# A change to a kernel

A Trainium2 kernel in raw Bass. Each change is traced through the code before it is run; then its result is given, and at the end why.

## The inputs

The reference program's inputs, by name, type and shape:

~~~text
x: float32 [2, 128, 512]
ctx_1024: float32 [2, 2048, 512]
mask_BxS2_bk0: bool [2, 2048]
L0_xattn_g1: float32 [512]
L0_xattn_b1: float32 [512]
L0_xattn_g2: float32 [512]
L0_xattn_b2: float32 [512]
L0_xattn_Wq: float32 [512, 1024]
L0_xattn_Wkv: float32 [512, 2048]
L0_xattn_Wout: float32 [1024, 512]
L0_attn_qw: float32 [512, 512]
L0_attn_kw: float32 [512, 512]
L0_attn_vw: float32 [512, 512]
L0_attn_ow: float32 [512, 512]
L0_ffn_Wg: float32 [512, 2048]
L0_ffn_bg: float32 [2048]
L0_ffn_Wu: float32 [512, 2048]
L0_ffn_bu: float32 [2048]
L0_ffn_Wd: float32 [2048, 512]
L0_ffn_bd: float32 [512]
L0_ffn_Wq: float32 [512, 512]
L0_ffn_keys: float32 [4, 64, 2, 64]
L0_ffn_down_embed: float32 [2048, 512]
L0_ffn_up_embed: float32 [2048, 512]
~~~

## The kernel

This version passes the check below. Parts that the changes do not touch are left out, as marked.

~~~python
from contextlib import ExitStack
import numpy as np
import concourse.bass as bass
from concourse import mybir
F32 = mybir.dt.float32
F32R = mybir.dt.float32r
U8 = mybir.dt.uint8
U32 = mybir.dt.uint32
ALU = mybir.AluOpType
ACT = mybir.ActivationFunctionType
AX = mybir.AxisListType
P = 128
EPS = 1e-5
HI, LO = 0, 1
def perceiver_layer(nc, x, ctx1024, mask, g1, b1, g2, b2, Wq, Wkv, Wout, qw, kw, vw, ow,
                    Wg, bg, Wu, bu, Wd, bd, fWq, keys, down, up, rope_cos, rope_sin, causal, select, out):
    B, L, D = x.shape
    N = ctx1024.shape[1]
    KD = D // P
# ... lines 20 to 22 left out
    CW = 512
    NT = CW // P
    ROUNDS = N // CW
# ... lines 26 to 29 left out
    XSC = DH ** -0.5
    SH, SD = 16, D // 16
    SSC = SD ** -0.5
    BIG = 1e30
    T2 = B * L
    F = Wg.shape[1]
    NEXP = down.shape[0]
    NK = 64
    RH = 4
    ETS = NEXP // P
    assert (B, L, D, N, F, NEXP) == (2, 128, 512, 2048, 2048, 2048)
    with ExitStack() as stack:
        def sb(name, shape, dt=F32):
            return stack.enter_context(nc.sbuf_tensor(name, shape, dt))
        def sem(name):
            return stack.enter_context(nc.semaphore(name))
        W = sb("W", [P, 16384], F32R)
        with nc.sbuf_tensor("QA", [P, 8192], F32R) as QA:
            pass
        with nc.sbuf_tensor("OTA", [P, 4096], F32R) as OTA:
# ... lines 50 to 55 stand in the diff
        work = sb("work", [P, 2048])
        xst = sb("xst", [P, CW])
        PT = sb("PT", [P, 2, 2, CW], F32R)
        O = sb("O", [P, B, INNER])
        xres = sb("xres", [P, B, D])
        ident = sb("ident", [P, P])
        vrow = sb("vrow", [48, P])
        vec = sb("vec", [P, 48])
        hbg = sb("hbg", [P, 16])
        mraw = sb("mraw", [P, CW], U8)
        st = sb("st", [P, 4, 6])
        mv = sb("mv", [P, 4, 2])
        rstd = sb("rstd", [P, 4])
        half = sb("half", [P, 4])
        mold = sb("mold", [P, B, H])
        mcur = sb("mcur", [P, 2, HG])
# ... lines 72 to 75 left out
        lsum = sb("lsum", [P, B, H])
        small = sb("small", [P, 64])
        pS = stack.enter_context(nc.psum_tensor("pS", [P, 2, 512], F32))
        pJ = stack.enter_context(nc.psum_tensor("pJ", [P, 2, 512], F32))
        pT = stack.enter_context(nc.psum_tensor("pT", [P, 2, 512], F32))
        pV = stack.enter_context(nc.psum_tensor("pV", [P, 512], F32))
        pX = stack.enter_context(nc.psum_tensor("pX", [P, 512], F32))
        WKV = W[:, :].rearrange("p (s k n) -> p s k n", s=2, k=KD)
        WQ = KV[:, :].rearrange("p (s k n) -> p s k n", s=2, k=KD)
        QT = QA[:, :].rearrange("p (s h t) -> p s h t", s=2, h=H)
        XT = XA[:, :].rearrange("p (c s k n) -> p c s k n", c=2, s=2, k=KD)
        KT = KV[:, 0:4096].rearrange("p (c s j n) -> p c s j n", c=2, s=2, j=2)
        VT = KV[:, 4096:8192].rearrange("p (c s t n) -> p c s t n", c=2, s=2, t=NT)
        SP = work[:, 0:1024].rearrange("p (c n) -> p c n", c=2)
        MB = work[:, 1024:2048].rearrange("p (c n) -> p c n", c=2)
        pVh = pV[:, :].rearrange("p (h s e) -> p h s e", h=HG, s=2)
# ... lines 92 to 101 stand in the diff
        s_mb = sem("s_mb")
        s_qk = sem("s_qk"); s_ttr = sem("s_ttr"); s_negm = sem("s_negm"); s_exp = sem("s_exp")
        s_proj = sem("s_proj"); s_kvh = sem("s_kvh"); s_kvl = sem("s_kvl")
        s_tr = sem("s_tr"); s_pth = sem("s_pth"); s_ptl = sem("s_ptl"); s_pv = sem("s_pv")
        s_dmt = sem("s_dmt"); s_dm = sem("s_dm"); s_alpha = sem("s_alpha"); s_lt = sem("s_lt"); s_osc = sem("s_osc"); s_ohalf = sem("s_ohalf"); s_oadd = sem("s_oadd")
        d_w = [sem(f"d_w{i}") for i in range(4)]; d_key = sem("d_key"); d_rope = sem("d_rope"); d_sel = sem("d_sel"); d_out = sem("d_out"); d_bd = sem("d_bd"); d_down = [sem("d_down0"), sem("d_down1")]; s_eh = sem("s_eh"); s_el = sem("s_el")
        s_whi = sem("s_whi"); s_wlo = sem("s_wlo"); s_wuse = sem("s_wuse")
        s_src = sem("s_src")
        s_tt = sem("s_tt"); s_th = sem("s_th"); s_tl = sem("s_tl")
        s_dve = sem("s_dve"); s_ln = sem("s_ln"); s_pn = sem("s_pn")
        s_y = sem("s_y"); s_qkv = sem("s_qkv"); s_mx = sem("s_mx")
        s_vh = sem("s_vh"); s_vl = sem("s_vl"); s_rope = sem("s_rope"); s_kz = sem("s_kz")
        s_sc = sem("s_sc"); s_sm = sem("s_sm"); s_se = sem("s_se"); s_pt2 = sem("s_pt2"); s_p2h = sem("s_p2h"); s_p2l = sem("s_p2l"); s_pv2 = sem("s_pv2")
        s_kt = sem("s_kt"); s_kh = sem("s_kh"); s_kl = sem("s_kl"); s_q2 = sem("s_q2"); s_q2h = sem("s_q2h"); s_q2l = sem("s_q2l"); s_sim = sem("s_sim")
        s_gu = sem("s_gu"); s_ge = sem("s_ge"); s_gur = sem("s_gur"); s_a = sem("s_a"); s_ah = sem("s_ah"); s_al = sem("s_al"); s_mo = sem("s_mo")
        s_dve2 = sem("s_dve2"); s_tk = sem("s_tk"); s_tke = sem("s_tke"); s_gn = sem("s_gn"); s_pl = sem("s_pl"); s_simc = sem("s_simc"); s_gt = sem("s_gt"); s_gh = sem("s_gh"); s_gl = sem("s_gl")
        s_selr = sem("s_selr"); s_iota = sem("s_iota")
        s_gd = sem("s_gd"); s_gexp = sem("s_gexp"); s_md = sem("s_md"); s_hs = sem("s_hs"); s_hs1 = sem("s_hs1"); s_dt = sem("s_dt"); s_dh = sem("s_dh"); s_dl = sem("s_dl")
        s_w = sem("s_w"); s_we = sem("s_we"); s_wr = sem("s_wr"); s_c = sem("s_c"); s_chi = sem("s_chi"); s_cl = sem("s_cl"); s_eo = sem("s_eo")
        s_ex = sem("s_ex"); s_exe = sem("s_exe"); s_fin = sem("s_fin")
        w4 = lambda w: w.rearrange("(k p) n -> p k n", p=P)
        blocks = [w4(Wout)[:, 0:4, :], w4(Wout)[:, 4:8, :], w4(qw), w4(kw), w4(vw), w4(ow), w4(fWq)]
        for f in range(4):
            blocks += [w4(Wg)[:, :, 512 * f:512 * f + 512], w4(Wu)[:, :, 512 * f:512 * f + 512],
                       w4(Wd)[:, 4 * f:4 * f + 4, :]]
        for f in range(4):
            blocks += [w4(down)[:, 4 * f:4 * f + 4, :], w4(up)[:, 4 * f:4 * f + 4, :]]
# ... lines 129 to 135 left out
        staged = lambda n: (raw[:, :], work[:, :], late[:, 0:2048], late[:, 2048:4096])[stage_of(n)]
# ... lines 137 to 172 left out
        hn = Of[:, 0:1024].rearrange("p (b n) -> p b n", b=B)
        an = Of[:, 1024:2048].rearrange("p (b n) -> p b n", b=B)
        def passed(eng):
            eng.sem_inc(s_passed, 1)
        s_passed = sem("s_passed")
# ... lines 178 to 202 left out
        IX = sb("IX", [P, 64], U32)
        delta = sb("delta", [1, P])
        exrow = sb("exrow", [1, T2])
        EXT = xst[:, 256:512]
# ... lines 207 to 209 left out
                return [FB + 3 * (q + 1) + {0: 0, 1: 1, 3: 2}[j]] if j != 2 else []
            return [EB + 1] if j == 1 else []
        def unit_of(u, first):
            return (u % B, u // B, u // B % 2) if first else (u // G, u % G, u % 2)
        LAT = G * HG
        def part_at(it, t, first, last):
            u, i = t // HG, t % HG
            if first and u < UNITS - 2:
                g, slot_ = u // B + 1, 2 * (u % B) + i // 2
                return (HG * g + slot_, slot_, g % 2, g, 1, True, HG * B * (g - 1)) if i % 2 else None
            if (first and u == UNITS - 2) or (last and u == UNITS - 1):
                return None
            U = UNITS * it + u
            return (HG * (U + 1) + i - (STEPS - LAT), i, (u + 1) % 2, (u + 1) % G, (u + 1) // G % 2, False, HG * U)
        block = stack.enter_context(nc.Block())
# ... lines 225 to 230 stand in the diff
                return op(KT[:, par, s, i, 0:T2 if lat else CW], src)
            if lat:
                return op(VT[:, par, s, i - 2, :], src)
            return op(VT[:, par, s, 2 * i - 4:2 * i - 2, :], src.rearrange("p (t n) -> p t n", t=2))
        @block.sync
        def _(sp):
            sp.dma_start(xres[:, :, :], x_v).then_inc(d_x, 16)
            for v, (w, at) in enumerate(((g1, 0), (b1, 4), (g2, 8), (b2, 12), (bg, 16), (bu, 32))):
                n = w.shape[0] // P
                sp.dma_start(vrow[at:at + n, :], w.rearrange("(a p) -> a p", p=P)).then_inc(d_vec, 16)
# ... lines 241 to 255 stand in the diff
                    r = 2 * it - 1
                    sp.wait_ge(s_xtr, 4 * r + 8)
                    passed(sp)
                    sp.wait_ge(s_mb, r + 1)
                    passed(sp)
                    load_chunk(0, it)
                if not last:
                    r = 2 * it
                    sp.wait_ge(s_xtr, 4 * r + 8)
                    passed(sp)
                    sp.wait_ge(s_mb, r + 1)
                    passed(sp)
                    load_chunk(1, it)
            round_(0, False)
            with sp.Fori(1, ROUNDS) as it:
                round_(it, False)
            sp.dma_start(rope[:, 0, :], rope_cos).then_inc(d_rope, 16)
            sp.dma_start(rope[:, 1, :], rope_sin).then_inc(d_rope, 16)
            sp.dma_start(cmask[:, :], causal).then_inc(d_rope, 16)
            order = list(range(EB + 2)) + [n + d for n in range(EB + 2, NB, 2) for d in (1, 0)]
            for n in order:
                if n == FB + 2:
                    sp.wait_ge(s_pv2, 8)
                    sp.dma_start(EQ, select).then_inc(d_sel, 16)
                    for side in range(2):
                        sp.dma_start(xst[0:NK, 256 * side:256 * side + 256].rearrange("k (h n) -> k h n", h=RH),
                                     keys.rearrange("h k p n -> p k h n")[side]).then_inc(d_key, 16)
                if n == FB + 4:
                    sp.wait_ge(s_tt, 14)
                    sp.dma_start(hn[:, 0, :], bd.partition_broadcast(P)).then_inc(d_bd, 16)
                if n == 0:
                    sp.wait_ge(s_xtr, 4 * 2 * ROUNDS + 4)
                if n == 2:
                    sp.wait_ge(s_qk, STEPS * (ROUNDS + 1))
                if n == 4:
                    sp.wait_ge(s_tr, STEPS * (ROUNDS + 1))
                if is_down(n):
                    q = (n - EB) // 2
                    for j in range(2):
                        if q == 0 and j == 0:
                            sp.wait_ge(s_wlo, n_split(users(n)[-1]) + 1)
                        elif q > 0:
                            sp.wait_ge(s_dt, 4 * q - 2 + 2 * j)
                        sp.dma_start(raw[:, 1024 * j:1024 * j + 1024].rearrange("p (k n) -> p k n", k=2),
                                     blocks[n][:, 2 * j:2 * j + 2, :]).then_inc(d_down[j], 16)
                    continue
                if n > EB + 3:
                    sp.wait_ge(s_el, n - EB - 3)
                elif users(n):
                    sp.wait_ge(s_wlo, n_split(users(n)[-1]) + 1)
                sp.dma_start(staged(n).rearrange("p (k n) -> p k n", k=4), blocks[n]).then_inc(d_w[stage_of(n)], 16)
            sp.wait_ge(s_fin, 1)
            sp.dma_start(out.rearrange("b p d -> p b d"), an).then_inc(d_out, 16)
            sp.wait_ge(d_out, 16)
# ... lines 310 to 319 stand in the diff
            def rsqrt(n, ready, count, done):
                pool.wait_ge(ready, count)
                gp.tensor_scalar(rstd[:, 0:n], mv[:, 0:n, 1], EPS, None, ALU.add).then_inc(s_rst, 1)
                rs_count[0] += 1
                pool.wait_ge(s_rst, rs_count[0])
                gp.tensor_tensor(rstd[:, 0:n], rstd[:, 0:n], half[:, 0:n], ALU.pow).then_inc(done, 1)
            def split_lo(n):
# ... lines 327 to 340 stand in the diff
                gp.tensor_scalar(rstd[:, :], mv[:, :, 1], EPS, None, ALU.add).then_inc(s_rst, 1)
                pool.wait_ge(s_rst, r + 3)
                gp.tensor_tensor(rstd[:, :], rstd[:, :], half[:, :], ALU.pow).then_inc(s_lat, 1)
            def unit(it, u, first):
                b, g, _ = unit_of(u, first)
                par = u % 2
                U = UNITS * it + u
                hs = slice(HG * g, HG * g + HG)
                pool.wait_ge(s_negm, HG * U + HG)
                if not first:
                    gp.tensor_tensor(dm[:, par, :], mold[:, b, hs], mcur[:, par, :], ALU.subtract).then_inc(s_dmt, 1)
                    pool.wait_ge(s_dmt, U - UNITS + 1)
                passed(pool)
                gp.tensor_copy(mold[:, b, hs], mcur[:, par, :]).then_inc(s_dm, 1)
                pool.wait_ge(s_exp, HG * U + HG)
                if first:
                    gp.tensor_copy(lsum[:, b, hs], rs[:, par, :]).then_inc(s_osc, 1)
                else:
                    pool.wait_ge(s_alpha, U - UNITS + 1)
                    gp.tensor_tensor(lsum[:, b, hs], lsum[:, b, hs], alpha[:, par, :], ALU.mult).then_inc(s_lt, 1)
                    ov = O[:, b, 256 * g:256 * g + 256].rearrange("p (h e) -> p h e", h=HG)
                    gp.tensor_tensor(ov, ov, alpha[:, par, :].unsqueeze(2).broadcast_to([P, HG, DH]), ALU.mult)
                    pool.wait_ge(s_lt, U - UNITS + 1)
                    gp.tensor_tensor(lsum[:, b, hs], lsum[:, b, hs], rs[:, par, :], ALU.add).then_inc(s_osc, 1)
            def round_(it, first, last):
                for u in range(UNITS):
# ... lines 367 to 369 left out
                    if prep and u % G in (1, 2):
                        for k in (2 * (u % G) - 2, 2 * (u % G) - 1):
                            block_lo(4 + 4 * r + k, k, 1 - c, CW)
# ... lines 373 to 381 left out
            def row_rstd(i, b):
                pool.wait_ge(s_ln, 2 * i + b + 1)
                gp.tensor_scalar(rstd[:, b:b + 1], mv[:, b:b + 1, 1], EPS, None, ALU.add).then_inc(s_rst, 1)
                pool.wait_ge(s_rst, 2 + 2 * ROUNDS + 2 * i + b + 1)
                gp.tensor_tensor(rstd[:, b:b + 1], rstd[:, b:b + 1], half[:, b:b + 1], ALU.pow).then_inc(s_pn, 1)
# ... lines 387 to 395 left out
            gp.memset(KV[:, 0:1024].bitcast(U32), 0).then_inc(s_kz, 1)
            gp.iota(IOTA, [[1, NK]], base=0, channel_multiplier=0, allow_small_or_imprecise_dtypes=True)
            gp.iota(W8, [[-1, 8]], base=8, channel_multiplier=0, allow_small_or_imprecise_dtypes=True)
            gp.memset(delta[:, :], 0.0).then_inc(s_iota, 1)
            pool.wait_ge(s_iota, 1)
            gp.memset(delta[:, P - 1:P], 1.0).then_inc(s_iota, 1)
# ... lines 402 to 405 left out
            for e in range(ETS):
                pool.wait_ge(s_md, e + 1)
                gp.tensor_tensor(MW[:, 0:512], MW[:, 0:512], MW[:, 512:1024], ALU.add).then_inc(s_hs1, 1)
                pool.wait_ge(s_hs1, e + 1)
                if e >= 2:
                    pool.wait_ge(s_c, e - 1)
                gp.tensor_tensor(HS[:, e % 2, :], MW[:, 0:256], MW[:, 256:512], ALU.add).then_inc(s_hs, 1)
        @block.scalar
        def _(act):
            ac = nc.scalar
            act.wait_ge(s_vt, 1)
            ac.activation(vec[:, :], pX[:, 0:48], ACT.Copy).then_inc(s_vec, 1)
            act.wait_ge(s_vec, 1)
            ac.mul(hbg[:, :], vec[:, Kbg:Kbg + 16], 0.5)
            act.wait_ge(d_wq, 32)
# ... lines 421 to 434 stand in the diff
                    wait_staged(act, n)
                    slot_free(act, n)
                cs = slice(0, 2048) if quarter is None else slice(512 * quarter, 512 * quarter + 512)
                ins = ac.activation(slot(n, HI)[:, cs], staged(n)[:, cs], ACT.Copy)
# ... lines 439 to 446 stand in the diff
                if m == 0:
# ... lines 448 to 455 stand in the diff
                    act.wait_ge(s_qk if i < 2 else s_pv, used)
                kv_copy(i, par, lat, HI, lambda dst, src: ac.activation(dst, src, ACT.Copy)).then_inc(s_kvh, 1)
            for i in range(HG):
                kv_hi(i, i, 0, 0, 1, True, 0)
            def round_(it, first, last):
                w = P if first else CW
                def pt_hi(t):
                    T = STEPS * it + t
                    act.wait_ge(s_tr, T + 1)
                    if not (first and t < 2):
                        act.wait_ge(s_pv, T - 1)
                    ac.activation(PT[:, t % 2, HI, 0:w], pT[:, t % 2, 0:w], ACT.Copy).then_inc(s_pth, 1)
                def rescale(u):
                    if not first:
                        U = UNITS * it + u
                        act.wait_ge(s_dm, U + 1)
                        ac.activation(alpha[:, u % 2, :], dm[:, u % 2, :], ACT.Exp, scale=XSC).then_inc(s_alpha, 1)
                for t in range(STEPS):
                    u, i, c = t // HG, t % HG, t // (STEPS // 2)
                    par = u % 2
                    T = STEPS * it + t
                    act.wait_ge(s_negm, T + 1)
                    if i == 0 and not (first and u < 2):
                        act.wait_ge(s_osc, UNITS * it + u - 1)
                    ac.activation(SP[:, t % 2, 0:w], SP[:, t % 2, 0:w], ACT.Exp, bias=negm[:, par, i:i + 1],
                                  scale=XSC, accum_out=rs[:, par, i:i + 1]).then_inc(s_exp, 1)
                    part = part_at(it, t, first, last)
                    if part:
                        kv_hi(*part)
                    if i == 0 and u > 0:
                        rescale(u - 1)
                    if t > 0:
# ... lines 488 to 494 stand in the diff
                        split_hi(1, t - STEPS + 3)
                rescale(UNITS - 1)
                pt_hi(STEPS - 1)
            round_(0, True, False)
            with act.Fori(1, ROUNDS) as it:
                round_(it, False, False)
            round_(ROUNDS, False, True)
            split_hi(1, 3)
            split_hi(2)
            nb = [0]
            def transposed_hi(dst, b, c0=0):
                act.wait_ge(s_tt, nb[0] + 1)
                ac.activation(dst[:, HI, c0:c0 + 4, L * b:L * b + L], pT[:, nb[0] % 2, :].rearrange("p (c t) -> p c t", c=4),
                              ACT.Copy).then_inc(s_th, 1)
                nb[0] += 1
# ... lines 510 to 514 left out
            def values_hi(b):
# ... lines 516 to 519 left out
                ac.activation(VV[:, HI, b, :], (pV, pX)[b][:, :], ACT.Copy).then_inc(s_vh, 1)
            def keys_hi(b):
# ... lines 522 to 524 left out
                for h in range(4):
                    rows = slice(SD * h, SD * h + SD)
                    last = ac.activation(KB[rows, HI, :, b, h, :], pT[rows, nb[0] % 2, :].rearrange("p (c t) -> p c t", c=4), ACT.Copy)
# ... lines 528 to 539 left out
            def p_hi(n):
# ... lines 541 to 543 left out
                ac.activation(PT[:, n % 2, HI, :], pJ[:, n % 2, :], ACT.Copy).then_inc(s_p2h, 1)
            for n in range(8):
                act.wait_ge(s_mx, n + 1)
                for i in range(4):
                    last = ac.activation(SM[:, n % 2, P * i:P * i + P], SM[:, n % 2, P * i:P * i + P], ACT.Exp,
                                         bias=negm[:, n % 2, i:i + 1], scale=SSC, accum_out=small[:, 4 * n + i:4 * n + i + 1])
# ... lines 550 to 564 left out
            ac.activation(KBk[0:NK, HI, :, 0:NK], kz[0:NK], ACT.Copy)
            ac.activation(KBk[NK:P, HI, :, NK:P], kz[NK:P], ACT.Copy).then_inc(s_kh, 1)
            transposed_hi(HT, 1)
            for j in range(2):
                act.wait_ge(s_q2, j + 1)
                ac.activation(QT2[:, HI, 2 * j:2 * j + 2, :], pS[:, j, :].rearrange("p (m t) -> p m t", m=2), ACT.Copy).then_inc(s_q2h, 1)
            act.wait_ge(d_sel, 16)
            ac.activation(KV[:, 1024:3072], EQ, ACT.Copy).then_inc(s_selr, 1)
            split_hi(FB + 2)
            def gate_tanh(ft):
# ... lines 575 to 577 left out
                ac.activation(MG[:, ft % 2, :], pS[:, ft % 2, 0:T2], ACT.Identity, bias=hbg[:, ft:ft + 1], scale=0.5)
                ac.activation(ME[:, ft % 2, :], pS[:, ft % 2, 0:T2], ACT.Tanh, bias=hbg[:, ft:ft + 1], scale=0.5).then_inc(s_ge, 1)
            gate_tanh(0)
            for ft in range(16):
# ... lines 582 to 584 left out
                ac.activation(ACTT[:, ft % 2, HI, :], MA[:, ft % 2, :], ACT.Copy).then_inc(s_ah, 1)
# ... lines 586 to 590 left out
                if ft < 10 and j == 1:
                    act.wait_ge(s_tk, 3 * (ft // 5) + 1)
                    ac.activation(EV, EV, ACT.Exp).then_inc(s_tke, 1)
                if ft < 10 and j == 2:
                    act.wait_ge(s_tk, 3 * (ft // 5) + 2)
                    ac.activation(ZS, ZS, ACT.Ln).then_inc(s_tke, 1)
                if ft < 10 and j == 3:
                    act.wait_ge(s_tk, 3 * (ft // 5) + 3)
                    ac.activation(EXC, EXC, ACT.Exp).then_inc(s_tke, 1)
                if ft in (6, 11):
                    b = ft // 11
                    act.wait_ge(s_gt, b + 1)
                    ac.activation(GX[:, HI, :, b, :], pJ[:, b, :].rearrange("p (h t) -> p h t", h=RH), ACT.Copy)
                    ac.activation(RT[:, :, b, :], pT[:, b, :].rearrange("p (h t) -> p h t", h=RH), ACT.Copy).then_inc(s_gh, 1)
            def front(e):
# ... lines 606 to 609 left out
                ac.activation(slot(n, HI)[:, 512 * (e % 4):512 * (e % 4) + 512], pS[:, 0, :], ACT.Copy).then_inc(s_dh, 1)
# ... lines 611 to 613 left out
                ac.activation(EW, pJ[:, :, :].rearrange("p a n -> p (a n)"), ACT.Exp).then_inc(s_gexp, 1)
            front(0)
            for e in range(ETS):
                if e + 1 < ETS:
                    front(e + 1)
                if e % 4 >= 2 and e < ETS - 4:
# ... lines 620 to 624 left out
                    ac.activation(slot(n, HI)[:, cs], staged(n)[:, cs], ACT.Copy).then_inc(s_eh, 1)
# ... lines 626 to 628 left out
                ac.activation(WE, pS[:, 1, 0:T2], ACT.Tanh, scale=0.5).then_inc(s_we, 1)
# ... lines 630 to 632 left out
                ac.activation(GT[:, e % 2, HI, :], WC[:, e % 2, :], ACT.Copy).then_inc(s_chi, 1)
        @block.vector
        def _(dve):
# ... lines 636 to 641 left out
            def low(dst, src, hi):
                return ve.tensor_tensor(dst, src, hi.bitcast(F32), ALU.subtract)
            dve.wait_ge(d_x, 16)
            for i, src in enumerate((xres, SP)):
                for b in range(B):
                    last = ve.bn_stats(st[:, b, :], src[:, b, :])
                link(last)
                for b in range(B):
                    last = ve.bn_aggr(mv[:, b, :], st[:, b, :])
                last.then_inc(s_stat, 1)
                dve.wait_ge(s_lat, i + 1)
                dve.wait_ge(s_stat, i + 1)
                for b in range(B):
                    last = ve.tensor_scalar(SP[:, b, :], src[:, b, :], mv[:, b, 0:1], rstd[:, b:b + 1], ALU.subtract, ALU.mult)
                if i == 0:
                    link(last)
                else:
                    last.then_inc(s_latn, 1)
            for j in range(2):
# ... lines 661 to 677 stand in the diff
                kv_copy(i, par, lat, LO, lambda dst, src: low(dst, src, hi)).then_inc(s_kvl, 1)
            for i in range(HG):
                kv_lo(i, i, 0, 0, 1, True, 0)
            def round_(it, first, last):
                w = P if first else CW
                def pt_lo(t):
                    dve.wait_ge(s_pth, STEPS * it + t + 1)
                    low(PT[:, t % 2, LO, 0:w], pT[:, t % 2, 0:w], PT[:, t % 2, HI, 0:w]).then_inc(s_ptl, 1)
                def add_output(u):
                    U = UNITS * it + u
                    b, g, _ = unit_of(u, first)
                    o = O[:, b, 256 * g:256 * g + 256].rearrange("p (h e) -> p h e", h=HG)
                    dve.wait_ge(s_pv, HG * U + HG)
                    dve.wait_ge(s_osc, U + 1)
                    if first:
                        ve.tensor_copy(o, pVh[:, :, HI, :]).then_inc(s_ohalf, 1)
# ... lines 694 to 696 left out
                    ve.tensor_tensor(o, pVh[:, :, LO, :], o, ALU.add).then_inc(s_oadd, 1)
                for t in range(STEPS):
# ... lines 699 to 712 left out
                    ve.tensor_tensor_reduce(out=SP[:, t % 2, 0:w], in0=pS[:, t % 2, 0:w], in1=MB[:, c, 0:w], scale=1.0,
# ... lines 714 to 734 left out
                    if prep and t % 16 in (4, 5):
# ... lines 736 to 739 left out
                        for k in (2 * (t % 16) - 8, 2 * (t % 16) - 7):
                            ins = ve.tensor_scalar(rawc[:, k, :], rawc[:, k, :], mv[:, k, 0:1], rstd[:, k:k + 1],
                                                   ALU.subtract, ALU.mult)
# ... lines 743 to 755 left out
            def transposed_lo(dst, b, c0=0):
                dve.wait_ge(s_th, nb[0] + 1)
                hi = dst[:, HI, c0:c0 + 4, L * b:L * b + L]
                low(dst[:, LO, c0:c0 + 4, L * b:L * b + L], pT[:, nb[0] % 2, :].rearrange("p (c t) -> p c t", c=4), hi).then_inc(s_tl, 1)
                nb[0] += 1
            def add_rows(i, b):
# ... lines 762 to 765 left out
                y = (pS[:, b, :], (pV, pX)[b][:, :])[i]
# ... lines 767 to 769 left out
            def norm_rows(i, b):
                dve.wait_ge(s_ln, 2 * i + b + 1)
                dve.wait_ge(s_pn, 2 * i + b + 1)
                ve.tensor_scalar(hn[:, b, :], xres[:, b, :], mv[:, b, 0:1], rstd[:, b:b + 1], ALU.subtract, ALU.mult).then_inc(s_src, 1)
# ... lines 774 to 783 left out
            ve.memset(KV[:, :].bitcast(U32), 0).then_inc(s_kz, 1)
# ... lines 785 to 791 left out
            def rotate(m, b):
# ... lines 793 to 804 left out
                ve.tensor_tensor(r[:, :, :, 0], RTMP[:, 0], RTMP[:, 1], ALU.subtract)
                ve.tensor_tensor(r[:, :, :, 1], RTMP[:, 2], RTMP[:, 3], ALU.add).then_inc(s_rope, 1)
                dve.wait_ge(s_rope, 2 * b + m + 1)
            def values_lo(b):
                dve.wait_ge(s_vh, b + 1)
                low(VV[:, LO, b, :], (pV, pX)[b][:, :], VV[:, HI, b, :]).then_inc(s_vl, 1)
            def keys_lo(b):
                dve.wait_ge(s_th, nb[0] + 1)
                for h in range(4):
                    rows = slice(SD * h, SD * h + SD)
                    last = low(KB[rows, LO, :, b, h, :], pT[rows, nb[0] % 2, :].rearrange("p (c t) -> p c t", c=4),
# ... lines 816 to 829 left out
            def row_max(n):
# ... lines 831 to 833 left out
                for i in range(4):
                    last = ve.tensor_tensor_reduce(out=SM[:, n % 2, P * i:P * i + P], in0=pS[:, n % 2, P * i:P * i + P],
                                                   in1=cmask[:, :], scale=1.0, scalar=-3e38, op0=ALU.add, op1=ALU.max,
# ... lines 837 to 840 left out
            def p_lo(n):
                dve.wait_ge(s_p2h, n + 1)
                low(PT[:, n % 2, LO, :], pJ[:, n % 2, :], PT[:, n % 2, HI, :]).then_inc(s_p2l, 1)
            def norm_heads(b):
# ... lines 845 to 847 left out
                ve.tensor_tensor(an[:, b, :].rearrange("p (h e) -> p h e", e=SD),
                                 (pV, pX)[b][:, :].rearrange("p (h e) -> p h e", e=SD),
# ... lines 850 to 868 left out
            low(KBk[0:NK, LO, :, 0:NK], kz[0:NK], KBk[0:NK, HI, :, 0:NK])
            low(KBk[NK:P, LO, :, NK:P], kz[NK:P], KBk[NK:P, HI, :, NK:P]).then_inc(s_kl, 1)
            transposed_lo(HT, 1)
            for j in range(2):
                dve.wait_ge(s_q2h, j + 1)
                low(QT2[:, LO, 2 * j:2 * j + 2, :], pS[:, j, :].rearrange("p (m t) -> p m t", m=2), QT2[:, HI, 2 * j:2 * j + 2, :]).then_inc(s_q2l, 1)
# ... lines 875 to 903 left out
            def top_sums(b):
# ... lines 905 to 909 left out
                ve.tensor_tensor(hk(EV), hk(VALS), hk(VALS)[:, :, 0:1].broadcast_to([P, RH, 8]), ALU.subtract).then_inc(s_tk, 1)
# ... lines 911 to 916 left out
            def place_x(b):
# ... lines 918 to 921 left out
                ve.tensor_tensor(EXC3, SC3, OFF.unsqueeze(2).broadcast_to([P, RH, NK]), ALU.subtract).then_inc(s_tk, 1)
                sim = SIM[:, b, :].rearrange("p (s h n) -> p s h n", s=2, h=RH)
                ve.tensor_tensor(GN[:, :, 0:NK], sim[:, 0], OFF.unsqueeze(2).broadcast_to([P, RH, NK]), ALU.subtract)
# ... lines 925 to 946 left out
            for ft in range(16):
# ... lines 948 to 950 left out
                ve.scalar_tensor_tensor(out=MA[:, ft % 2, :], in0=pS[:, ft % 2, T2:2 * T2], scalar=vec[:, Kbu + ft:Kbu + ft + 1],
                                        in1=MS, op0=ALU.add, op1=ALU.mult).then_inc(s_a, 1)
                dve.wait_ge(s_ah, ft + 1)
                low(ACTT[:, ft % 2, LO, :], MA[:, ft % 2, :], ACTT[:, ft % 2, HI, :]).then_inc(s_al, 1)
                if ft < 10:
                    (top_sides, top_sums, softmax_sum, place_x, place_y)[ft % 5](ft // 5)
                if ft in (6, 11):
                    b = ft // 11
                    dve.wait_ge(s_gh, b + 1)
                    low(GX[:, LO, :, b, :], pJ[:, b, :].rearrange("p (h t) -> p h t", h=RH), GX[:, HI, :, b, :]).then_inc(s_gl, 1)
                if ft == 12:
                    dve.wait_ge(s_ex, 1)
                    ve.tensor_copy(exrow[:, :], pJ[0:1, 0, 0:T2]).then_inc(s_exe, 1)
                if ft == 13:
                    dve.wait_ge(s_ex, 2)
                    ve.tensor_copy(EXT, pJ[:, 1, 0:T2]).then_inc(s_exe, 1)
            def front(e):
# ... lines 968 to 970 left out
                low(slot(n, LO)[:, cs], pS[:, 0, :], slot(n, HI)[:, cs]).then_inc(s_dl, 1)
# ... lines 972 to 977 left out
            for e in range(ETS):
# ... lines 979 to 981 left out
                link(ve.scalar_tensor_tensor(out=WR_, in0=WE, scalar=1.0, in1=pS[:, 1, 0:T2], op0=ALU.add, op1=ALU.mult))
# ... lines 983 to 988 left out
                low(GT[:, e % 2, LO, :], WC[:, e % 2, :], GT[:, e % 2, HI, :]).then_inc(s_cl, 1)
                if e % 4 >= 2 and e < ETS - 4:
# ... lines 991 to 993 left out
                    low(slot(n, LO)[:, cs], staged(n)[:, cs], slot(n, HI)[:, cs]).then_inc(s_el, 1)
            dve.wait_ge(s_eo, ETS)
            for b in range(B):
                last = ve.tensor_tensor(an[:, b, :], (pV, pX)[b][:, :], an[:, b, :], ALU.add)
            last.then_inc(s_fin, 1)
        @block.tensor
        def _(pe):
            te = nc.tensor
            def product(dst, a, b, start, stop):
                te.matmul(dst, a(HI), b(HI), start=start, stop=False)
                te.matmul(dst, a(HI), b(LO), start=False, stop=False)
                return te.matmul(dst, a(LO), b(HI), start=False, stop=stop)
            pe.wait_ge(d_vec, 96)
            pe.wait_ge(s_ident, 2)
            te.transpose(pX[:, 0:48], vrow[:, :], ident[0:48, 0:48]).then_inc(s_vt, 1)
# ... lines 1009 to 1018 stand in the diff
            for m in range(H // 2):
                if m >= 2:
                    pe.wait_ge(s_ql, m - 1)
                for k in range(KD):
                    last = product(pJ[:, m % 2, 0:T2], lambda s: WQ[:, s, k, P * m:P * m + P],
                                   lambda s: XT[:, 1, s, k, 0:T2], k == 0, k == KD - 1)
                last.then_inc(s_q, 1)
            def project(q, i, par, g, c, lat, used):
                if not (type(q) is int and q < 2):
                    pe.wait_ge(s_kvl, q - 1)
                if i < 2:
                    w = T2 if lat else CW
                    for k in range(KD):
                        last = product(pJ[:, i % 2, 0:w], lambda s: WKV[:, s, k, P * (2 * g + i):P * (2 * g + i + 1)],
                                       lambda s: XT[:, c, s, k, 0:w], k == 0, k == KD - 1)
                else:
                    for n, t in enumerate([i - 2] if lat else [2 * i - 4, 2 * i - 3]):
                        for k in range(KD):
                            last = product(pJ[:, i % 2, 256 * n:256 * n + 256],
                                           lambda s: XT[:, c, s, k, P * t:P * t + P],
# ... lines 1039 to 1045 stand in the diff
                w = P if first else CW
                tiles = w // P
                def transpose_p(t):
                    T = STEPS * it + t
                    pe.wait_ge(s_exp, T + 1)
                    if not (first and t < 2):
                        pe.wait_ge(s_ptl, T - 1)
                    for n in range(tiles):
                        last = te.transpose(pT[:, t % 2, P * n:P * n + P], SP[:, t % 2, P * n:P * n + P], ident[:, :])
                    last.then_inc(s_tr, 1)
                def values(t):
                    u, i = t // HG, t % HG
                    T = STEPS * it + t
                    U = UNITS * it + u
                    pe.wait_ge(s_ptl, T + 1)
                    b, g, par = unit_of(u, first)
# ... lines 1062 to 1065 left out
                    for n in range(tiles):
                        for s in (HI, LO):
                            last = te.matmul(pVh[:, i, :, :], PT[:, t % 2, s, P * n:P * n + P],
                                             VT[:, par, :, b if first else n, DH * i:DH * i + DH],
                                             start=n == 0 and s == HI, stop=n == tiles - 1 and s == LO)
                    last.then_inc(s_pv, 1)
                for t in range(STEPS):
# ... lines 1073 to 1083 left out
                    if part:
                        if i == 0 and u == G - 1 and not first:
                            pe.wait_ge(s_xT, 8 * it + 4)
                        if i == 0 and u == UNITS - 1:
                            pe.wait_ge(s_xT, 8 * it + 8)
                        project(*part)
                    k = t % (STEPS // 2) - 6
                    if 0 <= k < KD and ((c == 0 and not first) or (c == 1 and not last_round)):
# ... lines 1092 to 1094 left out
                        pe.wait_ge(s_xh, 4 + 4 * r + k)
                        for n in range(NT):
                            last = te.transpose(pX[:, P * n:P * n + P], rawc[:, n, P * k:P * k + P], ident[:, :])
                        last.then_inc(s_xtr, 1)
# ... lines 1099 to 1112 left out
            def transpose_rows(src, b, ready, count, c0=0):
# ... lines 1114 to 1116 left out
                for c in range(4):
                    last = te.transpose(pT[:, nb[0] % 2, P * c:P * c + P], src[:, b, P * (c0 + c):P * (c0 + c) + P], ident[:, :])
# ... lines 1119 to 1125 left out
            def rows(dst, src, b, n, k0=0, start=True, stop=True):
                for k in range(4):
                    last = product(dst, lambda s: src[:, s, k0 + k, L * b:L * b + L], lambda s: slot4(n, s)[:, k, :],
# ... lines 1129 to 1142 left out
            def project_rows(m, b):
                weight_ready(2 + m)
                rows((pS[:, b, :], pJ[:, b, :], (pV, pX)[b][:, :])[m], HT, b, 2 + m).then_inc(s_wuse if b == 1 else s_qkv, 1)
# ... lines 1146 to 1167 left out
            def transpose_probs(n):
# ... lines 1169 to 1171 left out
                for h in range(4):
                    last = te.transpose(pJ[:, n % 2, P * h:P * h + P], SM[:, n % 2, P * h:P * h + P], ident[:, :])
                last.then_inc(s_pt2, 1)
            def probs_values(n):
                b, c = n // 4, n % 4
                pe.wait_ge(s_p2l, n + 1)
                for h in range(4):
                    col = SD * (4 * c + h)
                    last = product((pV, pX)[b][:, col:col + SD], lambda s: PT[:, n % 2, s, P * h:P * h + P],
# ... lines 1181 to 1184 left out
            for n in range(8):
# ... lines 1186 to 1192 left out
                if n == 6:
                    pe.wait_ge(s_tl, 11)
                    weight_ready(5)
                    rows(pV[:, :], AT, 0, 5).then_inc(s_y, 1)
# ... lines 1197 to 1199 left out
            rows(pX[:, :], AT, 1, 5).then_inc(s_wuse, 1)
            transpose_rows(hn, 0, s_src, 7)
            pe.wait_ge(d_key, 32)
            for m in range(4):
                last = te.transpose(pJ[:, 1, NK * m:NK * m + NK], xst[0:NK, P * m:P * m + P], ident[0:NK, 0:NK])
# ... lines 1205 to 1208 left out
            for m in range(4):
                for k in range(4):
                    last = product(pS[:, m // 2, T2 * (m % 2):T2 * (m % 2) + T2],
# ... lines 1212 to 1221 left out
            def gate_up(ft):
# ... lines 1223 to 1225 left out
                for i in range(2):
# ... lines 1227 to 1229 left out
                    for k in range(4):
                        last = product(pS[:, ft % 2, T2 * i:T2 * i + T2], lambda s: slot4(n, s)[:, k, P * j:P * j + P],
# ... lines 1232 to 1234 left out
            def add_tile(coef, n, j, start, stop, done):
                for b in range(B):
                    last = product((pV, pX)[b][:, :], lambda s: coef[:, s, L * b:L * b + L], lambda s: slot4(n, s)[:, j, :],
# ... lines 1238 to 1240 left out
            for ft in range(16):
# ... lines 1242 to 1248 left out
                if ft in (5, 10):
                    b = ft // 10
                    pe.wait_ge(s_gn, b + 1)
                    for h in range(RH):
                        te.transpose(pJ[:, b, P * h:P * h + P], GN[:, h, :], ident[:, :])
                        last = te.transpose(pT[:, b, P * h:P * h + P], RN[:, h, :], ident[:, :])
                    last.then_inc(s_gt, 1)
                if ft == 11:
                    pe.wait_ge(s_gl, 2)
                    pe.wait_ge(s_simc, 2)
                    for b in range(B):
                        last = te.transpose(pJ[0:1, 0, P * b:P * b + P], EXB[:, b:b + 1], ident[:, :])
                    last.then_inc(s_ex, 1)
                if ft == 12:
                    pe.wait_ge(s_exe, 1)
                    te.matmul(pJ[:, 1, 0:T2], delta[:, :], exrow[:, :], start=True, stop=True).then_inc(s_ex, 1)
            def front(e):
# ... lines 1266 to 1271 left out
                for k in range(4):
                    last = te.transpose(pS[:, 0, P * k:P * k + P], raw[:, 512 * j + P * k:512 * j + P * k + P], ident[:, :])
# ... lines 1274 to 1277 left out
                for i in range(2):
                    te.matmul(pJ[:, i, :], SEL[:, e, :], GX[:, HI, 2 * i:2 * i + 2, :, :], start=True, stop=False)
                    te.matmul(pJ[:, i, :], SEL[:, e, :], GX[:, LO, 2 * i:2 * i + 2, :, :], start=False, stop=True)
                    last = te.matmul(pT[:, i, :], SEL[:, e, :], RT[:, 2 * i:2 * i + 2, :, :], start=True, stop=True)
                last.then_inc(s_gd, 1)
            def reach(e):
# ... lines 1284 to 1288 left out
                for k in range(4):
                    cs = slice(512 * j + P * k, 512 * j + P * k + P)
                    last = product(pS[:, 1, 0:T2], lambda s: slot(n, s)[:, cs], lambda s: HT[:, s, k, :], k == 0, k == 3)
# ... lines 1292 to 1337 left out
~~~

## The check

Each version is built for the chip and then run in the instruction-level simulator with its race detector on. The run must end, and the outputs must be finite and agree with the reference within bounds. A version can fail by a data race, a semaphore race, a deadlock, NaN or inf, wrong values, a read of memory that it has not written, or a refusal by the build. The simulator fills memory that was never written with NaN and refuses most reads of bytes that still belong to an earlier tile.

## Change 1, to the kernel above

~~~diff
--- before.py
+++ after.py
@@ -50,6 +50,8 @@
             pass
         tail = sb("tail", [P, 4096])
         late = sb("late", [P, 4096])
+        with nc.sbuf_tensor("XS", [P, 4096], F32) as XS:
+            pass
         XA = sb("XA", [P, 8192], F32R)
         KV = sb("KV", [P, 8192], F32R)
         raw = sb("raw", [P, 2048])
@@ -92,10 +94,10 @@
         rawc = raw[:, :].rearrange("p (t d) -> p t d", t=NT)
         Of = O[:, :, :].rearrange("p b n -> p (b n)")
         Kg1, Kb1, Kg2, Kb2, Kbg, Kbu = 0, 4, 8, 12, 16, 32
-        d_x = sem("d_x"); d_vec = sem("d_vec"); d_wq = sem("d_wq"); d_wkv = [sem("d_wkvA"), sem("d_wkvB")]
+        d_x = sem("d_x"); d_vec = sem("d_vec"); d_wq = sem("d_wq"); d_wkv = [sem(f"d_wkv{k}") for k in range(4)]
         d_raw = sem("d_raw"); d_mask = sem("d_mask")
         s_ident = sem("s_ident"); s_zero = sem("s_zero"); s_vt = sem("s_vt"); s_vec = sem("s_vec")
-        s_wqh = sem("s_wqh"); s_wql = sem("s_wql"); s_wkvh = sem("s_wkvh"); s_wkvl = sem("s_wkvl")
+        s_wqh = sem("s_wqh"); s_wql = sem("s_wql"); s_wkvh = sem("s_wkvh"); s_wkvl = sem("s_wkvl"); s_wkvl1 = sem("s_wkvl1")
         s_q = sem("s_q"); s_qh = sem("s_qh"); s_ql = sem("s_ql")
         s_stat = sem("s_stat"); s_rst = sem("s_rst"); s_lat = sem("s_lat"); s_latn = sem("s_latn"); s_bn = sem("s_bn"); s_ch = sem("s_chain")
         s_norm = sem("s_norm"); s_xtr = sem("s_xtr"); s_xh = sem("s_xh"); s_xT = sem("s_xT")
@@ -225,6 +227,8 @@
         x_v = x.rearrange("b p d -> p b d")
         ctx_v = ctx1024.rearrange("b (j n p) d -> b j p n d", n=NT, p=P)
         mask_v = mask.rearrange("b (j n) -> b j n", n=CW)
+        wkv_stage = lambda k: (XS[:, 0:2048], XS[:, 2048:4096], raw[:, :], Of)[k]
+        pL = (pX, pV)
         def kv_copy(i, par, lat, s, op):
             src = pJ[:, i % 2, 0:T2 if lat else CW]
             if i < 2:
@@ -241,15 +245,13 @@
             sp.dma_start(raw[:, :].rearrange("p (k n) -> p k n", k=2), w4(Wq)[:, 0:2, :]).then_inc(d_wq, 16)
             sp.dma_start(O[:, :, :], w4(Wq)[:, 2:4, :]).then_inc(d_wq, 16)
             for k in range(KD):
-                if k < 2:
-                    sp.wait_ge(s_wql, k + 1)
-                else:
-                    sp.wait_ge(s_wkvl, k - 1)
-                sp.dma_start((raw[:, :], Of)[k % 2], w4(Wkv)[:, k, :]).then_inc(d_wkv[k % 2], 16)
+                if k >= 2:
+                    sp.wait_ge(s_wql, k - 1)
+                sp.dma_start(wkv_stage(k), w4(Wkv)[:, k, :]).then_inc(d_wkv[k], 16)
             def load_chunk(b, j):
                 sp.dma_start(rawc, ctx_v[b, j]).then_inc(d_raw, 16)
                 sp.dma_start(mraw[:, :], mask_v[b, j].partition_broadcast(P)).then_inc(d_mask, 16)
-            sp.wait_ge(s_wkvl, 3)
+            sp.wait_ge(s_wkvl, 2)
             load_chunk(0, 0)
             def round_(it, last):
                 if not (type(it) is int and it == 0) and not last:
@@ -310,10 +312,8 @@
         @block.gpsimd
         def _(pool):
             gp = nc.gpsimd
+            gp.memset(half[:, :], -0.5).then_inc(s_zero, 1)
             gp.memset(ident[:, :], 0.0).then_inc(s_ident, 1)
-            gp.memset(half[:, :], -0.5).then_inc(s_zero, 1)
-            gp.memset(QA[:, :].bitcast(U32), 0).then_inc(s_zero, 1)
-            gp.memset(work[:, :], 0.0).then_inc(s_zero, 1)
             pool.wait_ge(s_ident, 1)
             gp.affine_select(out=ident[:, :], in_=ident[:, :], compare_op=ALU.not_equal, fill=1.0,
                              base=0, pattern=[[-1, P]], channel_multiplier=1).then_inc(s_ident, 1)
@@ -327,14 +327,21 @@
                 pool.wait_ge(s_whi, n_split(n) + 1)
                 gp.tensor_tensor(slot(n, LO), staged(n), slot(n, HI).bitcast(F32), ALU.subtract).then_inc(s_wlo, 1)
             rs_count = [0]
-            pool.wait_ge(s_zero, 3)
+            pool.wait_ge(s_zero, 1)
             rsqrt(2, s_stat, 1, s_lat)
             rsqrt(2, s_stat, 2, s_lat)
             def block_lo(e, k, c, n):
                 pool.wait_ge(s_xh, e + 1)
                 gp.tensor_tensor(XT[:, c, LO, k, 0:n], xst[:, 0:n], XT[:, c, HI, k, 0:n].bitcast(F32), ALU.subtract).then_inc(s_xT, 1)
+            gp.memset(work[:, :], 0.0).then_inc(s_zero, 1)
+            gp.memset(QA[:, :].bitcast(U32), 0).then_inc(s_zero, 1)
             for k in range(KD):
-                block_lo(k, k, 1, T2)
+                pool.wait_ge(s_xh, k + 1)
+                gp.tensor_tensor(XT[:, 1, LO, k, 0:T2], xst[:, T2 * (k % 2):T2 * (k % 2) + T2], XT[:, 1, HI, k, 0:T2].bitcast(F32),
+                                 ALU.subtract).then_inc(s_xT, 1)
+            for k in (0, 2, 3):
+                pool.wait_ge(s_wkvh, k + 1)
+                gp.tensor_tensor(WKV[:, LO, k, :], wkv_stage(k), WKV[:, HI, k, :].bitcast(F32), ALU.subtract).then_inc(s_wkvl, 1)
             def chunk_rstd(r):
                 pool.wait_ge(s_stat, r + 3)
                 passed(pool)
@@ -421,14 +428,13 @@
             ac.activation(WQ[:, HI, 0:2, :], raw[:, :].rearrange("p (k n) -> p k n", k=2), ACT.Copy).then_inc(s_wqh, 1)
             ac.activation(WQ[:, HI, 2:4, :], O[:, :, :], ACT.Copy).then_inc(s_wqh, 1)
             def wkv_hi(k):
-                act.wait_ge(d_wkv[k % 2], 16 * (k // 2 + 1))
-                ac.activation(WKV[:, HI, k, :], (raw[:, :], Of)[k % 2], ACT.Copy).then_inc(s_wkvh, 1)
-            def x_evac(e, k, c, n, kg, kb):
+                act.wait_ge(d_wkv[k], 16)
+                ac.activation(WKV[:, HI, k, :], wkv_stage(k), ACT.Copy).then_inc(s_wkvh, 1)
+            def x_evac(e, k, c, kg, kb):
                 act.wait_ge(s_xtr, e + 1)
-                if not (type(e) is int and e == 0):
-                    act.wait_ge(s_xT, e)
-                for dst in (xst[:, 0:n], XT[:, c, HI, k, 0:n]):
-                    last = ac.activation(dst, pX[:, 0:n], ACT.Identity, bias=vec[:, kb:kb + 1], scale=vec[:, kg:kg + 1])
+                act.wait_ge(s_xT, e)
+                for dst in (xst[:, :], XT[:, c, HI, k, :]):
+                    last = ac.activation(dst, pX[:, :], ACT.Identity, bias=vec[:, kb:kb + 1], scale=vec[:, kg:kg + 1])
                 last.then_inc(s_xh, 1)
             def split_hi(n, quarter=None):
                 if not quarter:
@@ -439,8 +445,14 @@
                 if quarter in (None, 3):
                     ins.then_inc(s_whi, 1)
             for k in range(KD):
-                x_evac(k, k, 1, T2, Kg2 + k, Kb2 + k)
-            for k in range(2):
+                act.wait_ge(s_xtr, k + 1)
+                if k >= 2:
+                    act.wait_ge(s_xT, k - 1)
+                for dst in (xst[:, T2 * (k % 2):T2 * (k % 2) + T2], XT[:, 1, HI, k, 0:T2]):
+                    last = ac.activation(dst, pL[k % 2][:, 0:T2], ACT.Identity, bias=vec[:, Kb2 + k:Kb2 + k + 1],
+                                         scale=vec[:, Kg2 + k:Kg2 + k + 1])
+                last.then_inc(s_xh, 1)
+            for k in range(KD):
                 wkv_hi(k)
             for m in range(H // 2):
                 act.wait_ge(s_q, m + 1)
@@ -448,8 +460,6 @@
                     act.wait_ge(s_zero, 3)
                 ac.activation(QT[0:DH, HI, 2 * m, :], pJ[0:DH, m % 2, 0:T2], ACT.Copy)
                 ac.activation(QT[DH:P, HI, 2 * m + 1, :], pJ[DH:P, m % 2, 0:T2], ACT.Copy).then_inc(s_qh, 1)
-                if m in (2, 5):
-                    wkv_hi(2 + m // 5)
             def kv_hi(q, i, par, g, c, lat, used):
                 act.wait_ge(s_proj, q + 1)
                 if not (type(used) is int and used == 0):
@@ -488,7 +498,7 @@
                         pt_hi(t - 1)
                     k = t % (STEPS // 2) - 6
                     if 0 <= k < KD and ((c == 0 and not first) or (c == 1 and not last)):
-                        x_evac(4 + 4 * (2 * it - 1 + c) + k, k, 1 - c, CW, Kg1 + k, Kb1 + k)
+                        x_evac(4 + 4 * (2 * it - 1 + c) + k, k, 1 - c, Kg1 + k, Kb1 + k)
                     if last and STEPS // 2 <= t < STEPS // 2 + 4:
                         split_hi(0, t - STEPS // 2)
                     if last and t >= STEPS - 4 + 1:
@@ -661,17 +671,12 @@
                 dve.wait_ge(s_wqh, j + 1)
                 src = (raw[:, :].rearrange("p (k n) -> p k n", k=2), O[:, :, :])[j]
                 low(WQ[:, LO, 2 * j:2 * j + 2, :], src, WQ[:, HI, 2 * j:2 * j + 2, :]).then_inc(s_wql, 1)
-            def wkv_lo(k):
-                dve.wait_ge(s_wkvh, k + 1)
-                low(WKV[:, LO, k, :], (raw[:, :], Of)[k % 2], WKV[:, HI, k, :]).then_inc(s_wkvl, 1)
-            for k in range(2):
-                wkv_lo(k)
+            dve.wait_ge(s_wkvh, 2)
+            low(WKV[:, LO, 1, :], wkv_stage(1), WKV[:, HI, 1, :]).then_inc(s_wkvl1, 1)
             for m in range(H // 2):
                 dve.wait_ge(s_qh, m + 1)
                 low(QT[0:DH, LO, 2 * m, :], pJ[0:DH, m % 2, 0:T2], QT[0:DH, HI, 2 * m, :])
                 low(QT[DH:P, LO, 2 * m + 1, :], pJ[DH:P, m % 2, 0:T2], QT[DH:P, HI, 2 * m + 1, :]).then_inc(s_ql, 1)
-                if m in (2, 5):
-                    wkv_lo(2 + m // 5)
             def kv_lo(q, i, par, g, c, lat, used):
                 dve.wait_ge(s_kvh, q + 1)
                 hi = kv_copy(i, par, lat, HI, lambda dst, src: dst)
@@ -1009,10 +1014,10 @@
             pe.wait_ge(s_vec, 1)
             pe.wait_ge(s_latn, 1)
             for k in range(KD):
-                if k > 0:
-                    pe.wait_ge(s_xh, k)
+                if k >= 2:
+                    pe.wait_ge(s_xh, k - 1)
                 for b in range(B):
-                    last = te.transpose(pX[:, P * b:P * b + P], SP[:, b, P * k:P * k + P], ident[:, :])
+                    last = te.transpose(pL[k % 2][:, P * b:P * b + P], SP[:, b, P * k:P * k + P], ident[:, :])
                 last.then_inc(s_xtr, 1)
             pe.wait_ge(s_xT, KD)
             pe.wait_ge(s_wql, 2)
@@ -1039,7 +1044,8 @@
                                            lambda s: WKV[:, s, k, INNER + 256 * g:INNER + 256 * g + 256], k == 0, k == KD - 1)
                 last.then_inc(s_proj, 1)
             pe.wait_ge(s_ql, H // 2)
-            pe.wait_ge(s_wkvl, KD)
+            pe.wait_ge(s_wkvl, KD - 1)
+            pe.wait_ge(s_wkvl1, 1)
             for i in range(HG):
                 project(i, i, 0, 0, 1, True, 0)
             def round_(it, first, last_round):
~~~

### Trace

1. The hunks in order.
- Allocation: `XS`, [P, 4096] F32, opened and closed just before `XA`, so it shares XA's first 16 KiB per partition.
- Semaphores: `d_wkv` grows from two to four; `s_wkvl1` is new.
- Helpers: `wkv_stage(k)` gives XS low, XS high, `raw`, `Of`; `pL = (pX, pV)`.
- Sync: the Wkv loads go to those four stages; `load_chunk(0, 0)` waits `s_wkvl` 2 instead of 3.
- Pool head: `half` is set first; the memsets of `work` and `QA` leave the head.
- Pool later: it waits `s_zero` 1; both memsets follow the two `rsqrt` calls; latent lows use halves of `xst`; Wkv lows for k = 0, 2, 3 are added.
- Scalar: `wkv_hi` uses one semaphore per stage, `x_evac` loses `n`, the latent evacuation alternates pX/pV and halves of xst, and all four `wkv_hi` come before the QT loop.
- Vector: only the Wkv low of k = 1 stays, signalled on `s_wkvl1`.
- Tensor: latent transposes alternate pX/pV with a wait two deep; before the first `project` it waits `s_wkvl` 3 and `s_wkvl1` 1.

2. XS over XA. `XT` is `(c s k n)` with 4096 elements per c, so XS is exactly XT[:, 0]. Do the latents collide with it? They write XT[:, 1, ...], elements 4096 to 8191, so they do not. The first write of XT[:, 0] is `x_evac` with 1 - c = 0 in round 0, which waits `s_xtr` 5. PE gives that increment only after `pe.wait_ge(s_wkvl, KD - 1)` and `pe.wait_ge(s_wkvl1, 1)`, hence after Pool's read of stage 0 and Vector's read of stage 1. Scalar's reads of both stages precede the lows through `s_wkvh`. The two XS loads have no wait, but nothing else touches those bytes earlier.

3. Staging in `raw` and `Of`. For k = 2 the load waits `s_wql` 1: Vector has read raw, and Scalar had read it before `s_wqh` 1. For k = 3 the load waits `s_wql` 2, the same for O. Each `d_wkv[k]` has one DMA and a wait for the full 16. Pool's low order is 0, 2, 3, so `s_wkvl` 2 means raw has been consumed, and its HI copy finished before `s_wkvh` 3. `load_chunk(0, 0)` is ordered.

4. Latent evacuation. k = 0 goes to pX and xst[0:256], k = 1 to pV and xst[256:512]. PE at k = 2 waits `s_xh` 1, and at k = 3 `s_xh` 2, so each bank has been read. Scalar at k = 2 waits `s_xT` 1, at k = 3 `s_xT` 2, so Pool has finished with each xst half. `pX[:, 0:48]` was read before `s_vec` 1, on which PE waits. Pool touches only SBUF. Its four lows bring `s_xT` to 4, which PE awaits. This part closes.

5. The relocated memsets, first `half`. It is the first Pool instruction and increments `s_zero` to 1; `pool.wait_ge(s_zero, 1)` covers it before `ALU.pow` reads it. QA: Scalar waits `s_zero` 3 before its first write of QT at m = 0, and the count is half 1, work 2, QA 3. QA is covered.

6. `work`. Here `SP = work[:, 0:1024]`, and Vector uses SP for the latents. The sequence by hand:
- i = 0: Vector takes statistics of xres, `s_stat` 1. Pool's `rsqrt(2, s_stat, 1, s_lat)` gives `s_lat` 1. Vector writes SP[:, b, :] from xres.
- i = 1: Vector runs `bn_stats` on SP, then `s_stat` 2. Pool's second rsqrt gives `s_lat` 2. Vector waits `s_lat` 2, reads SP as `src` and writes SP, then `s_latn` 1.
- PE waits `s_latn` 1 and transposes SP.

Pool's very next instruction after the second rsqrt is `gp.memset(work[:, :], 0.0).then_inc(s_zero, 1)`. Does any wait stand between them? The `def block_lo` between them emits nothing, and the first wait afterwards is `pool.wait_ge(s_xh, k + 1)`, behind both memsets.

7. Does an order follow indirectly? The memset comes after the pow that raises `s_lat` to 2, and Vector's `tensor_scalar` over SP starts from the same signal. Both are released by one event on different engines, and neither waits for the other: Vector's second pass waits only `s_lat` and `s_stat`, never `s_zero`. PE's waits on `s_vec` and `s_latn` do not involve `s_zero` either. So Pool's write of work[:, 0:1024] is unordered with Vector's read and write of the same bytes and with PE's transposes. The Trainium skill says engines run in parallel and meet only through semaphores. Its shared-port lock on SBUF between Vector and GpSimd is contention, not an order over data.

8. Was the old place different? There the memset was at the head, and `pool.wait_ge(s_zero, 3)` preceded the first rsqrt, so `s_lat` 1 ordered it before Vector's first write of SP. The change removes precisely that edge. In effect zeros can also overwrite the normalised latents, either before the second pass reads them or before PE transposes them.

9. MB, the other half of work: first-round reads come after Q products that depend on QT, hence on Scalar's `s_zero` 3. That half is ordered; only SP is at fault.

10. Deadlock check. Scalar runs four evacuations, then `wkv_hi` 0 to 3, then QT. Its loads need only `s_wql` 1 and 2, from Vector work that awaits `s_wqh`, issued by Scalar earlier. Vector's wait `s_wkvh` 2 comes before its QT lows; Scalar reaches that count without Vector. PE's Q loop uses `s_xT` 4 and `s_wql` 2, both attainable. Pool's lows await `s_wkvh` up to 4, also attainable. No cycle appears.

11. Build check. XS adds no net space, being released before the larger XA. Three more semaphores keep the printed list below the 256 on the core, of which some are reserved. The new Pool subtractions read and write SBUF only; the pV transposes write fp32 within one bank.

12. Weighing. The staging, the alternating banks and the new counts hold. The memset of `work` collides with live SP on every schedule in the sense of order, because no semaphore path joins it to Vector's second normalisation or to PE's transposes. Wrong values are a possible consequence, but the unordered access is met first. The forecast is a data race on work[:, 0:1024].

Verdict before the run: it fails with a data race (chance of passing: 3 in 100).

### Result

The version failed with a data race.

~~~text
RaceCondition: Single-core race (core 0)
READ(work) without proper synchronization with prior op WRITE(work) which is Pool instruction #13, but this READ is only synchronized with Pool instructions through #12.
Prior Instruction I-210 :  PL Memset out=[dt.float32@work_set:[[2048, 128], [1, 2048]]] mode=Const constant=0  update:S[s_zero]++1
Current Instruction I-2332 : DVE TensorScalarPtr wait:S[s_stat]>=2 out=[dt.float32@work_set:[[2048, 128], [1, 512]]] in=[dt.float32@work_set:[[2048, 128], [1, 512]], dt.float32@mv_set:[[8, 128], [1, 1]], dt.float32@rstd_set:[[4, 128], [1, 1]]] op0=AluOpType.subtract reverse0=False op1=AluOpType.mult reverse1=False apply_transpose=False is_tensor_scalar_addr=False is_scalar_tensor_tensor=False is_tensor_tensor_scan=False negate_second_output=False 
~~~

## Trying a fix

Steps 6 to 8 found it. I-210, Pool instruction #13, is the moved `work` memset; I-2332 is Vector's second-pass `tensor_scalar` over SP, released by `s_stat` 2 and ordered only through Pool #12, the pow. Only MB needs zeros, so the memset must leave SP alone.

~~~diff
--- before.py
+++ after.py
@@ -334,5 +334,5 @@
                 pool.wait_ge(s_xh, e + 1)
                 gp.tensor_tensor(XT[:, c, LO, k, 0:n], xst[:, 0:n], XT[:, c, HI, k, 0:n].bitcast(F32), ALU.subtract).then_inc(s_xT, 1)
-            gp.memset(work[:, :], 0.0).then_inc(s_zero, 1)
+            gp.memset(work[:, 1024:2048], 0.0).then_inc(s_zero, 1)
             gp.memset(QA[:, :].bitcast(U32), 0).then_inc(s_zero, 1)
             for k in range(KD):
~~~

The memset now writes only MB, disjoint from the SP bytes that Vector normalises and PE transposes. Both latent halves of SP are fully written by Vector, and later scores overwrite what they use. `s_zero` still reaches 3, so Scalar's wait before QT also orders first-round MB reads. No count or space changes. The remaining risk is a left-out line that relies on zeros in SP, or another fault hidden by this one. Chance of passing: 88 in 100.

The patched version passed the check.

The run confirms that clearing `work[:, 1024:2048]` alone removes the race, and the diff adds no wait; it was not run on a chip. It is a cure that gives up only zeros in SP. "released by `s_stat` 2" is incomplete: Vector also waits `s_lat` 2, which comes later. "Only MB needs zeros" rests partly on left-out lines, as do the first-round MB reads.

## Why change 1 failed

The rule that decides the case is in the message and in the Trainium skill's overview: engines run in parallel and only semaphores order them. Earlier the memset stood at Pool's head, and `pool.wait_ge(s_zero, 3)` came before the first rsqrt, so `s_lat` covered it.

A chip could be harmed too (not run): zeros can land on the latents before Vector reads them or PE transposes them.

The trace in hindsight. Steps 6 and 7 decided it, and step 8 names the lost edge correctly.

One phrase in step 7 is false: "Both are released by one event on different engines". Only Vector waits `s_lat` 2; the memset waits for nothing and merely follows the pow in Pool's queue. The finding stands without it. Step 10 also says too much with "Scalar reaches that count without Vector": Scalar's `wkv_hi` calls follow its four evacuations, which wait `s_xtr`, and PE raises that only after `s_latn` 1 from Vector. That Vector work stands before Vector's wait on `s_wkvh` 2, so there is still no cycle.

The recount of three added semaphores, of `s_wkvl` 2 covering raw (order 0, 2, 3) and of `s_xtr` 5 agrees. Step 9 on MB rests partly on left-out lines, where MB's other writers stand. The patched version keeps the XS staging, the pX/pV alternation and the new counts, and it passed, so the simulator finds no fault in them; that settles nothing about a chip.

To carry over. When a write moves later on its own engine, check that every access to its bytes on another engine is still ordered with it, by an increment raised after the write or by another chain of waits, and look for every view of the buffer (here SP inside `work`) that is already live there.
